# Order of the fillers and placing of the cross-attention weight splits in the last self-attention turn

A Trainium2 kernel in raw Bass, reviewed for correctness before it was run.

## The reference

~~~python
import numpy as np
import jax
import jax.numpy as jnp
def _softmax(x, axis=-1):
    return jax.nn.softmax(x, axis=axis)
def _gelu(x):
    return jax.nn.gelu(x, approximate=True)
def _silu(x):
    return jax.nn.silu(x)
def _sigmoid(x):
    return jax.nn.sigmoid(x)
def _layernorm(x, axis=-1, eps=1e-05):
    m = jnp.mean(x, axis=axis, keepdims=True)
    v = jnp.var(x, axis=axis, keepdims=True)
    return (x - m) / jnp.sqrt(v + eps)
def _scatter_add(tgt, idx, src, axis=0):
    return tgt.at[idx].add(src)
def _segment_sum(src, seg, n):
    return jax.ops.segment_sum(src, seg, n)
kernel_name = 'mk_decoder_postln_d1_seqx_r4_9bbc1a'
def setup_inputs(seed: int=0):
    np.random.seed(seed)
    _w = jnp.asarray
    def _rec_inputs():
        import jax
        import jax.numpy as jnp
        _rk = jax.random.key(seed)
        x = 7.22e-05 + 1 * jax.random.normal(jax.random.fold_in(_rk, 1), (8, 256, 512), jnp.float32)
        _lenS = 256 - jax.random.randint(jax.random.fold_in(_rk, 7), (8,), 0, max(1, 256 // 4) + 1, jnp.int32)
        _lenS2 = 256 - jax.random.randint(jax.random.fold_in(_rk, 8), (8,), 0, max(1, 256 // 4) + 1, jnp.int32)
        _ctx_512P = jax.random.normal(jax.random.fold_in(_rk, 11), (8, 16, 128), jnp.float32)
        _ctx_512c = jax.random.dirichlet(jax.random.fold_in(_rk, 511), 0.3 * jnp.ones((16,), jnp.float32), (8, 256))
        _ctx_512t = jnp.einsum('bsk,bkd->bsd', _ctx_512c, _ctx_512P)
        _ctx_512t = _ctx_512t * jax.lax.rsqrt(jnp.mean(jnp.square(_ctx_512t)) + 1e-12) * 0.953939
        ctx_512 = -0.000514642 + 1.00011 * (_ctx_512t + 0.3 * jax.random.normal(jax.random.fold_in(_rk, 611), (8, 256, 128), jnp.float32))
        return (x, ctx_512)
    x, ctx_512 = _rec_inputs()
    def _L0_attn_setup():
        import math
        import jax, jax.numpy as jnp
        import numpy as np
        N_EMBD = 512
        N_HEAD = 16
        N_KV_HEAD = 4
        HEAD_DIM = N_EMBD // N_HEAD
        GROUP = N_HEAD // N_KV_HEAD
        key = jax.random.key(seed)
        ks = jax.random.split(key, 6)
        B, T = (2, 512)
        s = 1.0 / math.sqrt(N_EMBD)
        x = jax.random.normal(ks[0], (B, T, N_EMBD), dtype=jnp.float32)
        Wq = jax.random.normal(ks[1], (N_EMBD, N_HEAD * HEAD_DIM), dtype=jnp.float32) * s
        Wk = jax.random.normal(ks[2], (N_EMBD, N_KV_HEAD * HEAD_DIM), dtype=jnp.float32) * s
        Wv = jax.random.normal(ks[3], (N_EMBD, N_KV_HEAD * HEAD_DIM), dtype=jnp.float32) * s
        Wo = jax.random.normal(ks[4], (N_EMBD, N_EMBD), dtype=jnp.float32) * s
        return {'x': x, 'Wq': Wq, 'Wk': Wk, 'Wv': Wv, 'Wo': Wo}
    _L0_attn_all = _L0_attn_setup()
    _L0_attn_in = {k: v for k, v in _L0_attn_all.items() if k in ('Wq', 'Wk', 'Wv', 'Wo')}
    del _L0_attn_all
    def _L0_xattn_setup():
        import jax, jax.numpy as jnp
        import numpy as np
        B, S, H, NH, L = (2, 512, 512, 16, 128)
        HD = H // NH
        key = jax.random.key(seed)
        k1, k2, k3, k4, k5 = jax.random.split(key, 5)
        scale = 0.02
        return {'q': jax.random.normal(k1, (B, S, H), dtype=jnp.float32), 'latent_kv': jax.random.normal(k2, (B, S, L), dtype=jnp.float32), 'Wq': jax.random.normal(k3, (H, H), dtype=jnp.float32) * scale, 'Wkv_expand': jax.random.normal(k4, (2 * H, L), dtype=jnp.float32) * scale, 'Wout': jax.random.normal(k5, (H, H), dtype=jnp.float32) * scale}
    _L0_xattn_all = _L0_xattn_setup()
    _L0_xattn_in = {k: v for k, v in _L0_xattn_all.items() if k in ('Wq', 'Wkv_expand', 'Wout')}
    del _L0_xattn_all
    def _L0_ffn_setup():
        import jax, jax.numpy as jnp
        import numpy as np
        import math
        B, S, D = (2, 512, 512)
        P = 4
        PW = 2
        L = 2
        STD = 0.02
        EPS = 1e-05
        def _layer_norm(x, g, b):
            m = jnp.mean(x, axis=-1, keepdims=True)
            v = jnp.mean(jnp.square(x - m), axis=-1, keepdims=True)
            return (x - m) * jax.lax.rsqrt(v + EPS) * g + b
        key = jax.random.key(seed)
        ks = jax.random.split(key, 16)
        n = lambda k, shape: jax.random.normal(k, shape, dtype=jnp.float32) * STD
        inp = {'x': jax.random.normal(ks[0], (B, S, D), dtype=jnp.float32), 'amp_w': n(ks[1], (D, D)), 'amp_b': jnp.zeros((D,), jnp.float32), 'ph_w': n(ks[2], (D, D)), 'ph_b': jnp.zeros((D,), jnp.float32), 'ent_w': n(ks[3], (L, D, P * D)), 'ent_b': jnp.zeros((L, P * D), jnp.float32), 'ent_pw': n(ks[4], (L, P * D, D)), 'ent_pb': jnp.zeros((L, D), jnp.float32), 'path_w': n(ks[5], (L, PW, D, D)), 'path_b': jnp.zeros((L, PW, D), jnp.float32), 'phase': jax.random.normal(ks[6], (L, PW, D), dtype=jnp.float32), 'ln3_g': jnp.ones((L, D), jnp.float32), 'ln3_b': jnp.zeros((L, D), jnp.float32), 'ln4_g': jnp.ones((L, D), jnp.float32), 'ln4_b': jnp.zeros((L, D), jnp.float32)}
        return inp
    _L0_ffn_all = _L0_ffn_setup()
    _L0_ffn_in = {k: v for k, v in _L0_ffn_all.items() if k in ('amp_w', 'amp_b', 'ph_w', 'ph_b', 'ent_w', 'ent_b', 'ent_pw', 'ent_pb', 'path_w', 'path_b', 'phase', 'ln3_g', 'ln3_b', 'ln4_g', 'ln4_b')}
    del _L0_ffn_all
    return {'x': x, 'ctx_512': ctx_512, 'L0_attn_Wq': _L0_attn_in['Wq'], 'L0_attn_Wk': _L0_attn_in['Wk'], 'L0_attn_Wv': _L0_attn_in['Wv'], 'L0_attn_Wo': _L0_attn_in['Wo'], 'L0_xattn_Wq': _L0_xattn_in['Wq'], 'L0_xattn_Wkv_expand': _L0_xattn_in['Wkv_expand'], 'L0_xattn_Wout': _L0_xattn_in['Wout'], 'L0_ffn_amp_w': _L0_ffn_in['amp_w'], 'L0_ffn_amp_b': _L0_ffn_in['amp_b'], 'L0_ffn_ph_w': _L0_ffn_in['ph_w'], 'L0_ffn_ph_b': _L0_ffn_in['ph_b'], 'L0_ffn_ent_w': _L0_ffn_in['ent_w'], 'L0_ffn_ent_b': _L0_ffn_in['ent_b'], 'L0_ffn_ent_pw': _L0_ffn_in['ent_pw'], 'L0_ffn_ent_pb': _L0_ffn_in['ent_pb'], 'L0_ffn_path_w': _L0_ffn_in['path_w'], 'L0_ffn_path_b': _L0_ffn_in['path_b'], 'L0_ffn_phase': _L0_ffn_in['phase'], 'L0_ffn_ln3_g': _L0_ffn_in['ln3_g'], 'L0_ffn_ln3_b': _L0_ffn_in['ln3_b'], 'L0_ffn_ln4_g': _L0_ffn_in['ln4_g'], 'L0_ffn_ln4_b': _L0_ffn_in['ln4_b']}
def reference(x, ctx_512, L0_attn_Wq, L0_attn_Wk, L0_attn_Wv, L0_attn_Wo, L0_xattn_Wq, L0_xattn_Wkv_expand, L0_xattn_Wout, L0_ffn_amp_w, L0_ffn_amp_b, L0_ffn_ph_w, L0_ffn_ph_b, L0_ffn_ent_w, L0_ffn_ent_b, L0_ffn_ent_pw, L0_ffn_ent_pb, L0_ffn_path_w, L0_ffn_path_b, L0_ffn_phase, L0_ffn_ln3_g, L0_ffn_ln3_b, L0_ffn_ln4_g, L0_ffn_ln4_b):
    import jax
    import jax.numpy as jnp
    def _L0_attn_ref(x, Wq, Wk, Wv, Wo):
        import math
        import jax, jax.numpy as jnp
        import numpy as np
        N_EMBD = 512
        N_HEAD = 16
        N_KV_HEAD = 4
        HEAD_DIM = N_EMBD // N_HEAD
        GROUP = N_HEAD // N_KV_HEAD
        B, T, _ = x.shape
        q = (x @ Wq).reshape(B, T, N_HEAD, HEAD_DIM).transpose(0, 2, 1, 3)
        k = (x @ Wk).reshape(B, T, N_KV_HEAD, HEAD_DIM).transpose(0, 2, 1, 3)
        v = (x @ Wv).reshape(B, T, N_KV_HEAD, HEAD_DIM).transpose(0, 2, 1, 3)
        k = jnp.repeat(k, GROUP, axis=1)
        v = jnp.repeat(v, GROUP, axis=1)
        scale = 1.0 / math.sqrt(HEAD_DIM)
        att = jnp.einsum('bhqd,bhkd->bhqk', q, k) * scale
        causal = jnp.tril(jnp.ones((T, T), dtype=bool))
        att = jnp.where(causal[None, None], att, -jnp.inf)
        att = jax.nn.softmax(att, axis=-1)
        y = jnp.einsum('bhqk,bhkd->bhqd', att, v)
        y = y.transpose(0, 2, 1, 3).reshape(B, T, N_EMBD)
        return y @ Wo
    def _L0_xattn_ref(q, latent_kv, Wq, Wkv_expand, Wout):
        import jax, jax.numpy as jnp
        import numpy as np
        B, S, H, NH, L = (2, 512, 512, 16, 128)
        HD = H // NH
        b, sq, _ = q.shape
        sk = latent_kv.shape[1]
        qp = q @ Wq.T
        kv = latent_kv @ Wkv_expand.T
        k, v = jnp.split(kv, 2, axis=-1)
        qh = qp.reshape(b, sq, NH, HD).transpose(0, 2, 1, 3)
        kh = k.reshape(b, sk, NH, HD).transpose(0, 2, 1, 3)
        vh = v.reshape(b, sk, NH, HD).transpose(0, 2, 1, 3)
        inv_sqrt_d = 1.0 / jnp.sqrt(jnp.float32(HD))
        scores = jnp.einsum('bhqd,bhkd->bhqk', qh, kh) * inv_sqrt_d
        causal = jnp.tril(jnp.ones((sq, sk), dtype=bool))
        scores = jnp.where(causal, scores, jnp.finfo(scores.dtype).min)
        attn = jax.nn.softmax(scores, axis=-1)
        out = jnp.einsum('bhqk,bhkd->bhqd', attn, vh)
        out = out.transpose(0, 2, 1, 3).reshape(b, sq, H)
        return out @ Wout.T
    def _L0_ffn_ref(x, amp_w, amp_b, ph_w, ph_b, ent_w, ent_b, ent_pw, ent_pb, path_w, path_b, phase, ln3_g, ln3_b, ln4_g, ln4_b):
        import jax, jax.numpy as jnp
        import numpy as np
        import math
        B, S, D = (2, 512, 512)
        P = 4
        PW = 2
        L = 2
        STD = 0.02
        EPS = 1e-05
        def _layer_norm(x, g, b):
            m = jnp.mean(x, axis=-1, keepdims=True)
            v = jnp.mean(jnp.square(x - m), axis=-1, keepdims=True)
            return (x - m) * jax.lax.rsqrt(v + EPS) * g + b
        amp = jax.nn.sigmoid(x @ amp_w + amp_b)
        ph = jnp.tanh(x @ ph_w + ph_b) * math.pi
        h = (jnp.cos(ph) + jnp.sin(ph)) * amp
        for l in range(L):
            e = h @ ent_w[l] + ent_b[l]
            ent = e @ ent_pw[l] + ent_pb[l]
            h = _layer_norm(h + ent, ln3_g[l], ln3_b[l])
            t = jnp.einsum('bsd,pdf->pbsf', h, path_w[l]) + path_b[l][:, None, None, :]
            mod = jnp.cos(phase[l]) + jnp.sin(phase[l])
            interf = jnp.sum(t * mod[:, None, None, :], axis=0)
            h = _layer_norm(h + interf, ln4_g[l], ln4_b[l])
        return h
    x = _layernorm(x + _L0_attn_ref(x, L0_attn_Wq, L0_attn_Wk, L0_attn_Wv, L0_attn_Wo), axis=-1)
    x = _layernorm(x + _L0_xattn_ref(x, ctx_512, L0_xattn_Wq, L0_xattn_Wkv_expand, L0_xattn_Wout), axis=-1)
    x = _layernorm(x + _L0_ffn_ref(x, L0_ffn_amp_w, L0_ffn_amp_b, L0_ffn_ph_w, L0_ffn_ph_b, L0_ffn_ent_w, L0_ffn_ent_b, L0_ffn_ent_pw, L0_ffn_ent_pb, L0_ffn_path_w, L0_ffn_path_b, L0_ffn_phase, L0_ffn_ln3_g, L0_ffn_ln3_b, L0_ffn_ln4_g, L0_ffn_ln4_b), axis=-1)
    return x
_drawn_inputs = setup_inputs
def setup_inputs(seed=0):
    import zlib
    import numpy as np
    out = dict(_drawn_inputs(seed))
    spreads = {'L0_ffn_amp_b': (0.0, 0.1),
     'L0_ffn_ph_b': (0.0, 0.1),
     'L0_ffn_ent_b': (0.0, 0.1),
     'L0_ffn_ent_pb': (0.0, 0.1),
     'L0_ffn_path_b': (0.0, 0.1),
     'L0_ffn_ln3_g': (1.0, 0.2),
     'L0_ffn_ln3_b': (0.0, 0.1),
     'L0_ffn_ln4_g': (1.0, 0.2),
     'L0_ffn_ln4_b': (0.0, 0.1)}
    factors = {'L0_xattn_Wq': 21.679}
    for name, (base, spread) in spreads.items():
        noise = np.random.default_rng([zlib.crc32(name.encode()), seed]).standard_normal(out[name].shape)
        drawn = base * np.exp(spread * noise) if base else spread * noise
        out[name] = jnp.asarray(drawn.astype(out[name].dtype))
    for name, factor in factors.items():
        out[name] = (out[name] * factor).astype(out[name].dtype)
    return out
~~~

## The kernel before

This version passed the check below.

Parts that the change does not touch are left out, as marked.

~~~python
from contextlib import ExitStack
import concourse.bass as bass
from concourse import mybir
F32 = mybir.dt.float32
F32R = mybir.dt.float32r
BF16 = mybir.dt.bfloat16
ALU = mybir.AluOpType
ACT = mybir.ActivationFunctionType
AX = mybir.AxisListType
P = 128
B, S, D = 8, 256, 512
L = 128
NH, HD = 16, 32
NKV = 4
KT = D // P
TT = S // P
HG = P // HD
NG = NH // HG
EW = 4 * D
ET = EW // P
NL, NP = 2, 2
BT = 4
NB = B * S // (BT * P)
EPS = 1e-5
SCALE = HD ** -0.5
MASKED = -1e30
SQRT_HALF = 0.5 ** 0.5
PI = 3.141592653589793
N_COLS = 2 * KT + 2 * (2 * NL - 1) * KT
MOD_LINKS = 12
KV = NKV * HD
OFF_K = 0
OFF_V = OFF_K + KT * KV
OFF_Q = OFF_V + KT * KV
OFF_WO = OFF_Q + KT * D
W_ATT = OFF_WO + KT * D
OFF_CKV, OFF_CQ, OFF_COUT = 0, OFF_Q, OFF_WO
OFF_AMP, OFF_PH = 0, KT * D
OFF_ENT = [0, 2 * KT * D]
OFF_PATH = [KT * D, 3 * KT * D]
W_FFN = 4 * KT * D
# ... lines 42 to 86 left out
def wait_alone(eng, sem, value, s_passed):
    eng.wait_ge(sem, value)
    eng.sem_inc(s_passed, 1)
def split_products(t, out, lhs, rhs, kts, first=True, last=True):
    for n, k in enumerate(kts):
        for m, (a, b) in enumerate(((0, 0), (0, 1), (1, 0))):
            ins = t.matmul(out, lhs(a, k), rhs(b, k), start=first and n == 0 and m == 0,
                           stop=last and n == len(kts) - 1 and m == 2, skip_group_check=True)
    return ins
def build(nc, A):
    with ExitStack() as whole:
        def sem(name):
            return whole.enter_context(nc.semaphore(name))
        def sb(ctx, name, shape, dt=F32):
            return ctx.enter_context(nc.sbuf_tensor(name, shape, dt))
        banks = [whole.enter_context(nc.psum_tensor(f"bank{i}", [P, 512], F32)) for i in range(8)]
        ident = sb(whole, "ident", [P, P])
        with ExitStack() as over:
            zone_raw = sb(over, "zone_raw", [P, 2 * 2 * KT * D])
        zone = sb(whole, "zone", [P, 2 * 2 * KT * D], F32R)
        xb0 = sb(whole, "xb0", [P, BT, D])
        s_const, s_passed = sem("s_const"), sem("s_passed")
        with ExitStack() as over:
            ffn = FeedForward(whole, over, sb, sem, A, zone, xb0, s_passed)
        attention = attention_phase(nc, whole, sb, sem, A, banks, zone, zone_raw, xb0, ident, s_const, s_passed, ffn)
        begin, *feed_forward = ffn_phase(sem, A, banks, zone, ident, s_passed, ffn, *attention[5:])
        with nc.Block() as block:
            @block.sync
            def _(q):
                for part in (attention[0], feed_forward[0]):
                    part(q)
            @block.gpsimd
            def _(g):
                begin(g)
                for part in (attention[1], feed_forward[1]):
                    part(g)
            @block.scalar
            def _(s):
                for part in (attention[2], feed_forward[2]):
                    part(s)
            @block.vector
            def _(v):
                for part in (attention[3], feed_forward[3]):
                    part(v)
            @block.tensor
            def _(t):
                for part in (attention[4], feed_forward[4]):
                    part(t)
class Turn:
    def __init__(self, before, own, after, base, r=None, stride=0, last=False):
        self.last = last
        self.before, self.own, self.after = before, own, after
        self.base, self.r, self.stride = base, r, stride
        self.par = base % 2
        self.unit, self.units = 0, 0
    def lin(self, per, off=0):
        const = per * self.base + off
        return const if self.r is None else self.r * (per * self.stride) + const
    def groups(self, first, per=1, off=0):
        return self.lin(per * NG, per * (first + 1) + off)
    def steps(self):
        return NG if self.own else 2
    def copied_by_scalar(self):
        return (0,) if self.own == "self" else (0, 1)
    def scored(self, i):
        return self.own is not None
    def turned(self, i):
        return i > 0 if self.before is None else (self.own is not None or i == 0)
    def closed(self, i):
        return i > 1 if self.before is None else (self.own is not None or i < 2)
    def group_kind(self, i):
        return self.own if i >= 0 else self.before
    def fillers(self, i):
        own, after = self.own, self.after
        wo = {"self": "wo", "cross": "wout", None: None}[self.before]
        U, out = ("fu", None), [[], [], [], []]
        if own == "self":
            out[0] += [("vt", 0), ("sq", 2), ("sq", 3)] if wo else [("sv", 1), ("sq", 3)]
            if after == "self" and wo:
                out[1] += [("sk", 0), ("sv", 0)]
                out[2] += [(wo, 0), ("sq", 0)]
                out[3] += [(wo, 1), ("sq", 1)]
            elif after == "self":
                out[1] += [("sk", 0), ("vt", 0)]
                out[2] += [("sq", 0), ("sv", 0)]
                out[3] += [("sq", 1)]
            else:
                out[1] += [("x1t", 0), ("x1t", 1), ("wo", 0)]
                out[2] += [("cq", 0), ("ck", 0), ("wo", 1), ("sp", 0)]
                out[3] += [("cq", 1), ("ck", 1), ("sp", 1)]
        elif own == "cross" and after:
            out[0] += [U, U, ("cq", 2), U] if wo != "wo" else [("cq", 2), ("cq", 3), ("sp", 2), U, U]
            if wo == "wo":
                out[1] += [("sp", 3), U, U, ("wo", 0), ("cv", 0), ("cv", 1), ("x1t", 0), U, U, ("x1t", 1), ("sp", 4)]
                out[2] += [U, ("wo", 1), ("ck", 0), ("sp", 5), U, ("cq", 0)]
                out[3] += [U, ("cq", 1), U, ("ck", 1)]
            else:
                out[1] += [U, ("cq", 3), U, ("cv", 0), ("cv", 1), ("x1t", 0), ("x1t", 1)]
                out[2] += [U, ("wout", 0), ("ck", 0), U, ("cq", 0)]
                out[3] += [U, ("wout", 1), U, ("cq", 1), ("ck", 1)] + ([("xt", 0), ("xt", 1)] if self.last else [])
        elif own == "cross":
            out[0] += [("cq", 2), ("cq", 3), ("gs", 0), ("gs", 1)]
            out[1] += [("cv", 0), ("wout", 0), ("cv", 1), ("gs", 2), ("gs", 3), ("gs", 4)]
            out[2] += [("xt", 2), ("xt", 3), ("wout", 1), ("gs", 5), ("gs", 6), ("gs", 7)]
            out[3] += [("ph", 0), ("amp", 0)]
        else:
            out[0] += [("ph", 1), ("amp", 1)]
            out[1] += [("ph", 2), ("amp", 2), ("wout", 0), ("wout", 1), ("eb", 0), ("eb", 1), ("ph", 3), ("amp", 3)]
        n, placed = self.unit, [name for slot in out for name in slot]
        for j, slot in enumerate(out):
            told = []
            for name in slot:
                if name != U:
                    told.append(name)
                    continue
                told.append(("fu", n))
                row = {1: n // 4 * 2 + 3, 3: n // 4 * 2 + 4}.get(n % 4, NL * ET)
                if row < NL * ET and ("sp", row) not in placed:
                    told.append(("sp", row))
                n += 1
            out[j] = told
        self.units = n - self.unit
        return out[i]
    def borrowed(self, i, j, n):
        if not self.own:
            return {(0, 0): 0, (0, 1): 1, (1, 0): 2, (1, 1): 0, (1, 4): T_BANKS[0], (1, 5): T_BANKS[1], (1, 6): 1, (1, 7): 2}.get((i, j))
        if n < 3:
            return None
        if self.own == "self" and self.after == "cross" and i == 2:
            return O_BANK if j == 2 else None
        if self.after is None and i == 1:
            return O_BANK if j == 2 else None
        unit = {2: 1 if n > 3 else None, 4: 2 if n > 6 else None}.get(j)
        return O_BANK if j == 1 else unit and T_BANKS[(UNITS_OF_STEP * (i - 1) + unit) % 2]
    def borrowed_unit(self, name):
        i, bank = self.slot[name], R_BANKS[self.at[name][0]]
        return next(u for u in (1, 2) if bank == T_BANKS[(UNITS_OF_STEP * (i - 1) + u) % 2])
    def products(self):
        return [item for i in range(self.steps()) for item in self.fillers(i) if item[0] not in NO_PRODUCT]
NO_PRODUCT = ("sp", "gs")
GATES = ("ph", "amp")
BY_VECTOR = ("eb",)
UNITS_OF_STEP = 3
PROLOGUE = [("sk", 0), ("sq", 0), ("sq", 1), ("sq", 2)]
SPLIT = ("sk", "sq", "ck", "cq", "x1t", "xt")
STACKED = ("sk", "sq", "ck", "cq")
P_BANKS = (3, 4)
T_BANKS, O_BANK = (5, 6), 7
S_BANKS = (0, 1, 2)
R_BANKS = P_BANKS + T_BANKS + (O_BANK,) + S_BANKS
class Products:
    def __init__(self, full, drained, s_hi):
        self.full, self.drained, self.s_hi = full, drained, s_hi
        self.made, self.split, self.turns_taken = [0] * len(R_BANKS), 0, 0
    def turn(self, turns):
        rounds = 1 if turns[0].r is None else turns[0].rounds
        made, split, taken = list(self.made), self.split, self.turns_taken
        for t in turns:
            t.at, t.hi_at, t.slot, t.past = {}, {}, {}, []
            for i in range(t.steps()):
                t.past.append(list(self.made))
                names = [name for name in t.fillers(i) if name[0] not in NO_PRODUCT]
                for j, name in enumerate(names):
                    t.slot[name] = i
# ... lines 251 to 294 left out
LOADS = 3 * 16
def attention_phase(nc, ctx, sb, sem, A, banks, zone, zone_raw, acc, ident, s_const, s_passed, ffn):
# ... lines 297 to 306 left out
    RR = 3
    raw = sb(ctx, "raw", [P, RR, 2, D])
    PW = S // 2 + S
    UNITS = "ABC"
# ... lines 311 to 321 left out
    GR = 2 * RR
# ... lines 323 to 326 left out
    WQ = 16
    WROWS = KT * P // WQ
# ... lines 329 to 366 left out
    pr = Products([sem(f"s1_full{i}") for i in range(len(R_BANKS))], [sem(f"s1_drained{i}") for i in range(len(R_BANKS))], sem("s1_hi"))
    pro = Turn(None, None, "self", -1)
    pro.at, pro.hi_at, pro.slot = {}, {}, {}
    for name in PROLOGUE:
        pr.count(pro.at, pro.hi_at, name)
    first = Turn(None, "self", "self", 0)
    selfs = [Turn("self", "self", "self", 1), Turn("self", "self", "self", 2)]
    last_self = Turn("self", "self", "cross", B - 1)
    first_cross = Turn("self", "cross", "cross", B)
    crosses = [Turn("cross", "cross", "cross", n, last=n == 2 * B - 2) for n in range(B + 1, 2 * B - 1)]
    last_cross = Turn("cross", "cross", None, 2 * B - 1)
    flush = Turn("cross", None, None, 2 * B)
    ROUNDS = (B - 2) // 2
    unit_at, unit_turn = 0, {}
    for ts in ([first], selfs, [last_self], [first_cross], *([t] for t in crosses), [last_cross], [flush]):
        for t in ts:
            if len(ts) == 2:
                t.r, t.rounds, t.stride = 0, ROUNDS, 2
            t.unit = unit_at
            t.fillers(0)
            unit_at += t.units
            for i in range(t.steps()):
                unit_turn.update({name[1]: t for name in t.fillers(i) if name[0] == "fu"})
        pr.turn(ts)
    assert unit_at == 2 * ET * NL
    def every_turn(eng, body):
        body(first)
        with eng.Fori(0, ROUNDS) as r:
            for t in selfs:
                t.r = r
                body(t)
        body(last_self)
        body(first_cross)
        for t in crosses:
            body(t)
        body(last_cross)
        body(flush)
    U = len(UNITS)
    raw_at, w_raw = 0, {}
    tiles = zone[:, :].rearrange("p (k h z d) -> p k h z d", k=4, h=2, z=2)
    gates = zone[:, :].rearrange("p (h c) -> p h c", h=2)
    for n, width in (("w_k", KT * KV), ("w_q", KT * D), ("w_v", KT * KV), ("w_o", KT * D)):
        w_raw[n] = zone_raw[:, raw_at:raw_at + width]
        raw_at += width
    s_wraw = {n: sem(f"s_raw_{n}") for n in w_raw}
    PARKED = 2 + KT
    PARKING = [2 * 4 * D + 2 * D, 2 * 4 * D + 3 * D] + [KT * KV + n * D for n in range(KT)]
    PARKED_FREE = 2
    modb = zone_raw[:, 3 * 4 * D:4 * 4 * D].rearrange("p (n d) -> p n d", n=NL * NP)
    s_wring = [sem(f"s_wring{i}") for i in range(PARKED + 2)]
    def piece_home(n):
        if n < PARKED:
            return zone_raw[:, PARKING[n]:PARKING[n] + D], s_wring[n], 16
        return x1b[:, n % 2, :], s_wring[PARKED + n % 2], 16 * ((n - PARKED) // 2 + 1)
    def gate_piece(g):
        return (g + OFF_PH // D) % (2 * KT)
    def piece_of(n):
        name, k, _ = CROSS_PIECES[n]
        return A[name][:, k * D:(k + 1) * D] if name == "w_ckv" else A[name][k * P:(k + 1) * P, :]
    s_whi, s_wlo, s_plo = sem("s_whi"), sem("s_wlo"), sem("s_plo")
    def by_columns(tile, i):
        return tile.rearrange("p (k n) -> p k n", k=KT)[:, :, i * P:(i + 1) * P]
    def by_rows(n, off):
        return [(n, [W(h, off + c, D) for h in range(2)], w_raw[n][:, c:c + D]) for c in range(0, w_raw[n].shape[1], D)]
    SELF_PIECES = by_rows("w_k", OFF_K) + [("w_q", [by_columns(w_q[:, h, :], i) for h in range(2)], by_columns(w_raw["w_q"], i)) for i in range(KT)] + \
                  by_rows("w_v", OFF_V) + by_rows("w_o", OFF_WO)
    CROSS_PIECES = [("w_ckv", 0, OFF_CKV)] + [("w_cq", c, OFF_CQ + c * D) for c in range(KT)] + [("w_ckv", 1, OFF_CKV + D)] + \
                   [("w_cout", c, OFF_COUT + c * D) for c in range(KT)]
    KEYS, QUERIES, VALUES, OUTPUTS = 1, 1 + KT, 2 + KT, 2 + 2 * KT
    C_KEYS, C_QUERIES, C_VALUES, C_OUTPUTS = OUTPUTS + 1, OUTPUTS + 1 + KT, OUTPUTS + 2 + KT, OUTPUTS + 2 + 2 * KT
    BY_GPSIMD = range(C_KEYS, C_QUERIES)
    def split_at(t, i, early):
        if t is first and i >= 2 and not early:
            return VALUES + 2 * (i - 2), VALUES + 2 * (i - 1)
        if t is last_self:
            return {(0, False): (OUTPUTS, C_KEYS + 2), (1, False): (C_KEYS + 2, C_QUERIES), (2, True): (C_QUERIES, C_VALUES)}.get((i, early), (0, 0))
        if t is first_cross and i >= 2 and not early:
            return C_VALUES + 2 * (i - 2), C_VALUES + 2 * (i - 1)
        return 0, 0
    if True:
        def sync(q):
            xT_of = A["xT"].rearrange("(k p) (b s) -> b p k s", p=P, b=B)
            ctx_of = A["ctxT"].rearrange("p (b s) -> b p s", b=B)
            x_of, x1_of, x2_of = (A[n].rearrange("b (t p) d -> b p t d", p=P) for n in ("x", "x1", "x2"))
            def load_weights(n):
                k = w_raw[n].shape[1] // A[n].shape[1]
                q.dma_start(w_raw[n].rearrange("p (k n) -> p k n", k=k), A[n].rearrange("(k p) n -> p k n", p=P)).then_inc(s_wraw[n], 16)
            def load_piece(n):
                if n >= PARKED + 2:
                    wait_alone(q, s_wlo, OUTPUTS + n - 2 + 1, s_passed)
                home, s_home, _ = piece_home(n)
                q.dma_start(home, piece_of(n)).then_inc(s_home, 16)
            def load_row(row):
                if row >= RR:
                    wait_alone(q, s_flo, row - RR + 1, s_passed)
                    wait_alone(q, s_fb, row - RR + 1, s_passed)
                l, kt = divmod(row, ET)
                for z, n in enumerate(("ent_wT", "ent_pw")):
                    q.dma_start(raw[:, row % RR, z, :], A[n][l, kt * P:(kt + 1) * P, :]).then_inc(s_fraw[row % RR], 16)
            def load_gate(g):
                if g < GR:
                    wait_alone(q, s_flo, NL * ET, s_passed)
                    wait_alone(q, s_fb, NL * ET, s_passed)
                else:
                    wait_alone(q, s_glo, g - GR + 1, s_passed)
                w, c = divmod(gate_piece(g), KT)
                q.dma_start(gate_raw[:, g % GR, :], A["gate_w"][w, c * P:(c + 1) * P, :]).then_inc(s_graw[g % GR], 16)
            def sum_out(t, n):
                l, m = n // (ET // 2 * KT), n % KT
                pr.wait_drained(q, t, ("fu", n))
                q.sem_inc(s_passed, 1)
                q.dma_start(A["fd"][l, 0][:, m, :], acc[:, m, :]).then_inc(s_fd[m], 16)
                if m == KT - 1:
                    wait_alone(q, s_fb, ET * (l + 1), s_passed)
                    q.dma_start(A["fd"][l, 0][:, KT, :], bias_sums[l]).then_inc(s_fd[KT], 16)
            def path_index(t):
                return t.par, (t.base // 2 if t.r is None else t.r + t.base // 2)
            def load_path(t):
                wait_alone(q, s_pst, t.lin(16), s_passed)
                l, k = path_index(t)
                q.dma_start(pair, A["path_w"][l][k]).then_inc(s_pw, 16)
            def store_path(t):
                wait_alone(q, s_pc, t.lin(1, 1), s_passed)
                l, k = path_index(t)
                q.dma_start(A["fd"][l, 1].rearrange("p k d -> k p d")[k], pair[:, 0, :]).then_inc(s_pst, 16)
            q.dma_start(xT_raw, xT_of[0]).then_inc(s_xT, 16)
            load_weights("w_k")
            load_weights("w_q")
            for l in range(NL):
                rows = slice(l * WROWS, (l + 1) * WROWS)
                q.dma_start(waves[rows, :].rearrange("r (w q) -> r w q", w=NP), A["phase"][l * NP * KT:(l + 1) * NP * KT, :].rearrange("(w k) (g q) -> (k g) w q", w=NP, q=WQ)).then_inc(s_phase, 16)
            load_weights("w_v")
            for l in range(NL):
                q.dma_start(path_rows[l * WROWS:(l + 1) * WROWS, :].rearrange("r (w q) -> r w q", w=NP), A["path_b"][l].rearrange("w (r q) -> r w q", q=WQ)).then_inc(s_pb, 16)
            def store(t):
                wait_alone(q, s_norm, t.lin(TT), s_passed)
                to = x1_of[t.lin(1, -1)] if t.before == "self" else x2_of[t.lin(1, -1 - B)]
                q.dma_start(to, xres[:, :, :]).then_inc(s_xo, 16)
                if t.r is not None:
                    wait_alone(q, s_xo, t.lin(16), s_passed)
            def stack_q(t, name, n):
                kind, i = name
                pr.wait_drained(q, t, name)
                q.sem_inc(s_passed, 1)
                if n.base > 0:
                    wait_alone(q, s_S, n.lin(U * NG, U * (i + 1 - NG)), s_passed)
                for row, part in enumerate((0, 1, 0)):
                    q.dma_start(q3[row:K3:3, i, :, :].bitcast(F32), stage[:, i, part, :].bitcast(F32)).then_inc(s_qst[i], 16)
            def stack_k(t, name, n):
                kind, i = name
                pr.wait_drained(q, t, name)
                q.sem_inc(s_passed, 1)
                if kind == "sk" and n.base > 1:
                    wait_alone(q, s_S, n.lin(U * NG, -U * NG), s_passed)
                if kind == "ck":
                    wait_alone(q, s_S, n.lin(U * NG, U * (2 * i + 2 - NG)), s_passed)
                for row, part in enumerate((0, 0, 1)):
# ... lines 524 to 530 left out
            def stack(t, name):
                n = t if name[0] in ("sq", "cq") and name[1] >= 2 and t is not pro else next_turn(t)
                if name[0] in ("sk", "ck"):
                    stack_k(t, name, n)
                elif name[0] in ("sq", "cq"):
                    stack_q(t, name, n)
            for name in PROLOGUE:
# ... lines 538 to 541 left out
            def body(t):
# ... lines 543 to 621 left out
                for i in range(t.steps()):
                    for name in t.fillers(i):
                        if name[0] == "sp":
                            if name[1] == 0:
                                store_path(t)
# ... lines 627 to 640 left out
        def gpsimd(g):
# ... lines 642 to 659 left out
            HALF = D // 2
            halves = (slice(0, HALF), slice(HALF, D))
            def piece_lo(n):
                off, src = CROSS_PIECES[n - OUTPUTS][2], piece_home(n - OUTPUTS)[0]
                g.wait_ge(s_whi, n + 1)
                for c in halves:
                    ins = g.tensor_tensor(W(1, off + c.start, HALF), src[:, c], W(0, off + c.start, HALF).bitcast(F32), ALU.subtract)
                ins.then_inc(s_plo, 1)
            def body(t):
# ... lines 669 to 713 left out
                for i in range(t.steps()):
# ... lines 715 to 723 left out
                    for name in t.fillers(i):
                        if name[0] in ("wo", "wout"):
                            rstd_of(name)
                        elif name[0] == "sp":
                            row_lo(name[1])
                    if t.own == "self" and i == (1 if t is last_self else 3 if t is first else 2):
# ... lines 730 to 739 left out
            M = 1.5 * 2 ** 23
# ... lines 741 to 757 left out
        def scalar(s):
            def weights(first, last):
                for n in range(first, last):
                    if n < OUTPUTS:
                        name, (to, _), src = SELF_PIECES[n]
                        s.wait_ge(s_wraw[name], 16)
                    else:
                        m = n - OUTPUTS
                        to, (src, s_home, value) = W(0, CROSS_PIECES[m][2], D), piece_home(m)
                        s.wait_ge(s_home, value)
                    s.activation(to, src, ACT.Copy).then_inc(s_whi, 1)
            def hi(t, name, out, scale=1.0):
                pr.wait_full(s, t, name)
                src = pr.tile(t, name, banks)[:, 0:512 if len(out.shape) == 3 else out.shape[1]]
# ... lines 772 to 774 left out
            def values(t, name, out):
                pr.wait_full(s, t, name)
                pr.drain(t, name, s.activation(out, pr.tile(t, name, banks)[:, 0:out.shape[1]], ACT.Copy))
            def projection(t, name):
                kind, i = name
                if kind in ("sq", "cq"):
                    uses = t.lin(LOADS, LOADS if i < 2 else 0)
                    if t.base > 0 or (i < 2 and t.base == 0):
                        s.wait_ge(s_qst[i], uses)
                    hi(t, name, stage[:, i, 0, :], SCALE)
                elif kind == "sk":
                    if t.base >= 0:
                        s.wait_ge(s_kst, t.lin(LOADS, LOADS))
                    hi(t, name, kstage[:, 0, 0:S])
                elif kind == "ck":
                    s.wait_ge(s_kst, t.lin(2 * LOADS, LOADS * (B + i) - 2 * LOADS * (B - 1)))
                    hi(t, name, kstage[:, 0, :])
# ... lines 792 to 795 left out
                elif kind == "cv":
                    values(t, name, cv[:, i, :])
                elif kind == "sp":
                    row_hi(i)
                elif kind == "gs":
# ... lines 801 to 805 left out
            def row_hi(row):
                if row == 0:
                    s.wait_ge(s_wlo, OUTPUTS + PARKED)
                if row == 3:
                    s.wait_ge(s_pc, B)
# ... lines 811 to 815 left out
            def gate(m):
# ... lines 817 to 820 left out
                pr.drain(t_ph, ("ph", m), ffn.phase(s, m, pr.tile(t_ph, ("ph", m), banks)))
# ... lines 822 to 824 left out
                pr.drain(t_amp, ("amp", m), ffn.amplitude(s, m, pr.tile(t_amp, ("amp", m), banks)))
# ... lines 826 to 838 left out
            def body(t):
# ... lines 840 to 872 left out
                for i in range(t.steps()):
                    step(i)
                    weights(*split_at(t, i, True))
                    for name in t.fillers(i):
                        if name[0] not in GATES + BY_VECTOR:
                            projection(t, name)
                    if t is first_cross and i == 2:
                        pr.wait_full(s, t, ("wo", TT - 1))
                    weights(*split_at(t, i, False))
                    if t is last_cross and i == NG - 1:
                        s.preload_act_table_set("silu_and_others")
# ... lines 884 to 895 left out
        def vector(v):
            def weights(first, last):
                for n in range(first, last):
                    if n < OUTPUTS:
                        _, (hi, to), src = SELF_PIECES[n]
                    else:
                        (hi, to), src = (W(h, CROSS_PIECES[n - OUTPUTS][2], D) for h in range(2)), piece_home(n - OUTPUTS)[0]
                    if n in BY_GPSIMD:
                        continue
# ... lines 905 to 910 left out
            def lo(t, name, hi, out, scale=1.0):
                pr.wait_hi(v, t, name)
                src = pr.tile(t, name, banks)[:, 0:512 if len(out.shape) == 3 else out.shape[1]]
# ... lines 914 to 916 left out
            def projection(t, name):
                kind, i = name
                if kind in ("sq", "cq"):
                    lo(t, name, stage[:, i, 0, :], stage[:, i, 1, :], SCALE)
                elif kind == "sk":
                    lo(t, name, kstage[:, 0, 0:S], kstage[:, 1, 0:S])
                elif kind == "ck":
                    lo(t, name, kstage[:, 0, :], kstage[:, 1, :])
                elif kind == "x1t":
# ... lines 926 to 930 left out
                elif kind == "eb":
                    pr.wait_full(v, t, name)
                    pr.drain(t, name, v.tensor_tensor(ffn.bias[:, 2 * i, :], pr.tile(t, name, banks)[:, :], ffn.ent_bias[:, i, :], ALU.add))
# ... lines 934 to 937 left out
                elif kind == "sv":
                    pr.wait_full(v, t, name)
                    pr.drain(t, name, v.tensor_copy(vT, pr.tile(t, name, banks)[:, 0:S]))
                    pr.wait_drained(v, t, name)
                    v.sem_inc(s_vT, 1)
                elif kind == "vt":
                    pr.wait_full(v, t, name)
                    pr.drain(t, name, v.tensor_copy(sv[:, t.par, :, :], pr.tile(t, name, banks)[:, 0:S].rearrange("p (t k) -> p t k", t=TT)))
                elif kind == "sp":
                    row_bias(i)
                elif kind == "fu":
# ... lines 949 to 961 left out
            def add_unit(t, name):
# ... lines 963 to 965 left out
                if chunk == 0:
                    if l:
                        v.wait_ge(s_fd[m], 16 * l)
                    ins = v.tensor_copy(acc[:, m, :], pr.tile(t, name, banks)[:, :])
                else:
                    pr.wait_drained(v, unit_turn[n - KT], ("fu", n - KT))
                    ins = v.tensor_tensor(acc[:, m, :], pr.tile(t, name, banks)[:, :], acc[:, m, :], ALU.add)
# ... lines 973 to 980 left out
            def body(t):
# ... lines 982 to 1015 left out
                def add_and_measure(name):
# ... lines 1017 to 1020 left out
                    ins = v.tensor_tensor(xres[:, i, :], pr.tile(t, name, banks)[:, :], xres[:, i, :], ALU.add)
# ... lines 1022 to 1034 left out
                for i in range(t.steps()):
# ... lines 1036 to 1039 left out
                    if ready and not (t is last_self and i == 2):
                        normalise(*ready)
                        ready = None
                    weights(*split_at(t, i, True))
                    for name in t.fillers(i):
                        if name[0] in ("wo", "wout"):
                            done, ready = ready, add_and_measure(name)
                            if done:
# ... lines 1048 to 1050 left out
                    if ready and i == t.steps() - 1:
                        normalise(*ready)
                    weights(*split_at(t, i, False))
                    if t is flush and i == 0:
                        ffn.half_columns(v)
# ... lines 1056 to 1062 left out
        def tensor(t_):
            def free(t, name):
                pr.wait_free(t_, t, name)
                i, bank = t.slot.get(name, 0), R_BANKS[t.at[name][0]]
                if bank in T_BANKS and t.own and (t.before or i > 0):
                    t_.wait_ge(s_cp[t.borrowed_unit(name)], t.groups(i - 1))
# ... lines 1069 to 1072 left out
            def feature_major(t, name, w, src, kts, at=0):
                free(t, name)
                pr.filled(t, name, split_products(t_, pr.tile(t, name, banks)[:, 0:S], w, src, kts))
            def token_major(t, name, src, w, kts, width):
                free(t, name)
                pr.filled(t, name, split_products(t_, pr.tile(t, name, banks)[:, 0:width], src, w, kts))
            def weight(off, h, row, first_, n):
                return W(h, off + row * D + first_, n)
            def project_out(t, name, off):
# ... lines 1082 to 1086 left out
                pr.filled(t, name, split_products(t_, pr.tile(t, name, banks)[:, :], lambda h, c: oT[:, par, h, c, i * P:(i + 1) * P],
                                                  lambda h, c: weight(off, h, c, 0, D), range(KT)))
            def fused(t, name):
# ... lines 1090 to 1095 left out
                bank = pr.tile(t, name, banks)
                ins = split_products(t_, bank[:, :], lambda h, k: tiles[:, (row + k) % 4, h, 0, cols],
                                     lambda h, k: tiles[:, (row + k) % 4, h, 1, :], range(2), last=not starts)
                if starts:
                    ins = t_.matmul(bank[:, cols], ident[:, :], ident[:, :], start=False, stop=True, skip_group_check=True)
                pr.filled(t, name, ins)
            def projection(t, name):
# ... lines 1103 to 1114 left out
                elif kind == "vt":
                    t_.wait_ge(s_vT, t.lin(1, 1))
                    free(t, name)
                    for u in range(TT):
                        ins = t_.transpose(pr.tile(t, name, banks)[:, u * KV:(u + 1) * KV], vT[:, u * P:(u + 1) * P], ident[:, :])
                    pr.filled(t, name, ins)
                elif kind in ("sq", "cq"):
                    par, off = nxt if i < 2 or t is pro else own, OFF_Q if kind == "sq" else OFF_CQ
                    if kind == "cq" and i == 0:
                        for u in range(TT):
                            pr.wait_drained(t_, t, ("x1t", u))
                    feature_major(t, name, lambda h, c: weight(off, h, c, i * P, P), lambda h, c: xT[:, par, h, c, :], range(KT))
                elif kind == "ck":
# ... lines 1128 to 1130 left out
                    for g in (0, 1):
                        ins = split_products(t_, pr.tile(t, name, banks)[:, g * S:(g + 1) * S], lambda h, c: weight(OFF_CKV, h, 0, (2 * i + g) * P, P),
# ... lines 1133 to 1136 left out
                elif kind == "fu":
                    fused(t, name)
                elif kind == "wo":
                    project_out(t, name, OFF_WO)
                elif kind == "wout":
                    project_out(t, name, OFF_COUT)
                elif kind == "x1t":
# ... lines 1144 to 1146 left out
                    for c in range(KT):
                        ins = t_.transpose(pr.tile(t, name, banks)[:, c * P:(c + 1) * P], x1b[:, i, c * P:(c + 1) * P], ident[:, :])
                    pr.filled(t, name, ins)
                elif kind == "xt":
# ... lines 1151 to 1156 left out
                    for c in range(KT):
                        ins = t_.transpose(pr.tile(t, name, banks)[:, c * P:(c + 1) * P], src[:, c * P:(c + 1) * P], ident[:, :])
                    pr.filled(t, name, ins)
                elif kind == "eb":
# ... lines 1161 to 1163 left out
                    pr.filled(t, name, t_.matmul(pr.tile(t, name, banks)[:, :], ffn.ones[:, :], ffn.sums[:, i, :], start=True, stop=True))
                elif kind in GATES:
# ... lines 1166 to 1170 left out
                    pr.filled(t, name, gate_products(t_, pr.tile(t, name, banks), gates, xT, kind, i))
# ... lines 1172 to 1176 left out
            def body(t):
# ... lines 1178 to 1188 left out
                def scores(i, u, kh, qh):
# ... lines 1190 to 1194 left out
                    for c, j in enumerate(heads):
                        ins = t_.matmul(bank[:, c * width:(c + 1) * width], qh[:, j, at:at + P], kh[:, j, 0:width], start=c == 0, stop=c == len(heads) - 1, skip_group_check=True)
                    ins.then_inc(s_S, 1)
                def transposes(i, u):
# ... lines 1199 to 1209 left out
                def outputs(i):
# ... lines 1211 to 1225 left out
                    for kt in range(2):
                        for j in range(HG):
                            v_ = cv[:, kt, HD * (HG * g + j):HD * (HG * g + j + 1)] if own == "cross" else sv[:, par, kt, HD * j:HD * (j + 1)]
                            t_.matmul(bank[HD * j:HD * (j + 1), kt * P:S], v_, probT[:, j, kt * S:S + kt * P],
                                      start=kt == 0, stop=kt == 1, skip_group_check=True)
                    t_.wait_ge(s_wide, n)
                    for qt in range(TT):
                        ins = t_.transpose(bank[:, S + qt * P:S + (qt + 1) * P], rwide[:, i % 2, qt, :], ident[:, :])
                    ins.then_inc(s_O, 1)
                for i in range(t.steps()):
# ... lines 1236 to 1244 left out
                    for name in t.fillers(i):
                        if t is last_self and name == ("ck", 0):
                            t_.wait_ge(s_wlo, C_KEYS)
                        if t is last_self and name == ("cq", 0):
                            t_.wait_ge(s_plo, len(BY_GPSIMD))
                        if t is first_cross and name == ("cv", 0):
                            t_.wait_ge(s_wlo, C_VALUES)
                        if name in (("wo", 0), ("wout", 0)):
                            t_.wait_ge(s_wlo, OUTPUTS if name[0] == "wo" else C_OUTPUTS)
                        if name[0] not in NO_PRODUCT:
                            projection(t, name)
# ... lines 1256 to 1268 left out
def ffn_order(last):
    UN = 2 * NL * BT
# ... lines 1271 to 1379 left out
def ffn_phase(sem, A, banks, zone, ident, s_passed, ffn, scores_free, stored):
    UN = 2 * NL * BT
# ... lines 1382 to 1398 left out
    LN = UN + BT
    NORMS = list(range(UN - BT + 1)) + [u for i in range(BT - 1) for u in (UN + i, UN - BT + i + 1)] + [UN + BT - 1]
    LAST_NORMS = list(range(UN - BT + 2)) + [u for i in range(BT - 2) for u in (UN + i, UN - BT + i + 2)] + [UN + BT - 2, UN + BT - 1]
    norms = [NORMS] * (NB - 1) + [LAST_NORMS]
    number = [{u: n + 1 for n, u in enumerate(order)} for order in norms]
    BY_GPSIMD = BT // 2
    plan_pro = Plan(full, drained)
    BANKS = T_BANKS + (O_BANK,) + P_BANKS + S_BANKS
# ... lines 1407 to 1420 left out
    def shift(s, k):
        c = 2 * KT + 2 * KT * s + KT + k
        return cols[:, c:c + 1]
    if True:
        def sync(q):
            x2_of = A["x2"].rearrange("(n b) (t p) d -> n p (b t) d", p=P, b=BT // TT)
# ... lines 1427 to 1670 left out
def layout(inputs):
# ... lines 1672 to 1677 left out
    wckv = a["xattn_Wkv_expand"].T
    wo = a["attn_Wo"].reshape(NKV, NH // NKV, HD, D).transpose(1, 0, 2, 3).reshape(D, D)
    col = lambda v: v.reshape(-1, P).T
    g3, b3, g4, b4 = (a[f"ffn_{n}"] for n in ("ln3_g", "ln3_b", "ln4_g", "ln4_b"))
    return {
# ... lines 1683 to 1687 left out
        "w_q": c(wq),
        "w_o": c(wo),
        "w_cq": c(heads_inside(a["xattn_Wq"].T)),
        "w_ckv": c(np.concatenate([heads_inside(wckv[:, :D]), wckv[:, D:]], axis=1)),
# ... lines 1692 to 1704 left out
def kernel(**inputs):
    import concourse.bacc as bacc
    from concourse.bass_utils import run_bass_kernel_spmd
    nc = bacc.Bacc("TRN2", target_bir_lowering=False, num_devices=1)
    arrays = layout(inputs)
    A = {n: nc.dram_tensor(f"in_{n}", v.shape, mybir.dt.from_np(v.dtype), kind="ExternalInput").ap() for n, v in arrays.items()}
    A["out"] = nc.dram_tensor("out", (B, S, D), F32, kind="ExternalOutput").ap()
    for n, shape in (("x1", (B, S, D)), ("x2", (B, S, D)), ("fd", (NL, 2, P, KT + 1, D)), ("mod", (NL, NP, KT, P)), ("path_bias", (NL, D))):
        A[n] = nc.dram_tensor(n, shape, F32, kind="Internal").ap()
# ... lines 1714 to 1717 left out
~~~

## The change

In the last self-attention turn, before cross attention begins, the second output projection of the previous batch is moved to the front of step 2. Its residual add and statistics can then start earlier, ahead of the first cross query and key projections. The split of the cross value weights into high and low parts moves from the start of step 2 to the end of step 3, because the first product that reads those weights is `("cv", 0)` in the next turn. This should take split work on ScalarE and VectorE out of a crowded step.

~~~diff
--- before.py
+++ after.py
@@ -171,9 +171,9 @@
                 out[2] += [("sq", 0), ("sv", 0)]
                 out[3] += [("sq", 1)]
             else:
                 out[1] += [("x1t", 0), ("x1t", 1), ("wo", 0)]
-                out[2] += [("cq", 0), ("ck", 0), ("wo", 1), ("sp", 0)]
+                out[2] += [("wo", 1), ("cq", 0), ("ck", 0), ("sp", 0)]
                 out[3] += [("cq", 1), ("ck", 1), ("sp", 1)]
         elif own == "cross" and after:
             out[0] += [U, U, ("cq", 2), U] if wo != "wo" else [("cq", 2), ("cq", 3), ("sp", 2), U, U]
             if wo == "wo":
@@ -438,9 +438,9 @@
     def split_at(t, i, early):
         if t is first and i >= 2 and not early:
             return VALUES + 2 * (i - 2), VALUES + 2 * (i - 1)
         if t is last_self:
-            return {(0, False): (OUTPUTS, C_KEYS + 2), (1, False): (C_KEYS + 2, C_QUERIES), (2, True): (C_QUERIES, C_VALUES)}.get((i, early), (0, 0))
+            return {(0, False): (OUTPUTS, C_KEYS + 2), (1, False): (C_KEYS + 2, C_QUERIES), (3, False): (C_QUERIES, C_VALUES)}.get((i, early), (0, 0))
         if t is first_cross and i >= 2 and not early:
             return C_VALUES + 2 * (i - 2), C_VALUES + 2 * (i - 1)
         return 0, 0
     if True:
~~~

## The check

The check is the build for the chip, then a run in the instruction-level simulator with its race detector on. The run must end, and the outputs must be finite and agree with the reference within bounds. The ways it can end:

A. it passes
B. a data race: two accesses to the same memory (SBUF, PSUM or DRAM) that nothing orders, a PSUM bank conflict among them
C. a semaphore race: a wait that different increments can meet, or an increment or clear that is not ordered with a wait and can change what the wait sees
D. deadlock or hang: instructions wait on each other for ever, whether the build finds the cycle, the simulator stops, or the run times out
E. NaN or inf turns up in an output or on the way
F. wrong values: finite, but they differ from the reference by more than the check allows
G. a read of memory that was never written or still holds another tile's data, or an access out of bounds
H. the build refuses the kernel: no space, an operand or instruction that the hardware rules do not allow, or a check of the builder such as low-precision accumulation
I. the chip stops the program with an error

## The review, before the run

**Piece numbers.** With `KT` = 4, `OUTPUTS` = 10, `C_KEYS` = 11, `C_QUERIES` = 15 and `C_VALUES` = 16. Piece 10 is the cross key weight, 11 to 14 are the query weights (`BY_GPSIMD`), 15 is the value weight and 16 to 19 are the output weights. The edit moves `weights(15, 16)` in `last_self` from `(2, True)`, ahead of the step 2 fillers, to `(3, False)`, behind the step 3 fillers. `scalar` and `vector` both take this from `split_at`.

**Who needs piece 15.**
- `("cv", 0)` in `first_cross` waits `t_.wait_ge(s_wlo, C_VALUES)`, which is 16. That is one turn later and still satisfiable.
- `("sp", 0)` also needs it and stays in `out[2]` of `last_self`. On ScalarE it runs `row_hi(0)`, which begins `s.wait_ge(s_wlo, OUTPUTS + PARKED)`. `PARKED` = 2 + `KT` = 6, so this wait is also for 16. It protects the parked pieces in `zone_raw` before FFN rows overwrite that memory.

**Count of `s_wlo` at that wait.** VectorE raises `s_wlo` for each low part, and GpSimd raises only `s_plo`. The four query pieces must be credited to `s_wlo` somewhere in the omitted lines, since `C_OUTPUTS` = 20 was reached before the change. Even with all four credited, pieces 0 to 14 give at most 15. The sixteenth count is piece 15's own.

**Who can supply it.** VectorE's low part of piece 15 subtracts the high part. That high part is `s.activation(to, src, ACT.Copy).then_inc(s_whi, 1)` in `scalar`'s `weights`. The visible GpSimd twin waits `g.wait_ge(s_whi, n + 1)`, and VectorE needs the same bound of 16.

ScalarE's body for a step is `step(i)`, the early weights, the fillers, then the late weights. In step 2 it reaches `row_hi(0)` with `s_whi` = 15 and stops. The activation that would raise `s_whi` to 16 is now behind that wait in the same in-order stream, at the end of step 3. VectorE's copy of the call is in its own step 3 and could not proceed without ScalarE in any case. The cycle is ScalarE `s_wlo >= 16`, VectorE piece 15, ScalarE piece 15. Nothing else increments either semaphore. In the old placement the activation came just before the fillers of the same step, so the wait could be met.

**Filler order and banks.** Step 2 still has three products, so `borrowed` still returns `O_BANK` for `j == 2`. That product is now `("ck", 0)` instead of `("wo", 1)`. `ck` fills 512 columns, one whole bank. Borrowing the output bank for a split product has a precedent: `("cq", 3)` at `j == 1` of step 0 in `first_cross`. Waits go by name through `pr`, so they follow the new assignment, though part of `free` is omitted.

**Other waits of step 2.**
- `("ck", 0)` needs `s_wlo >= 11`, given by piece 10 at the end of step 0.
- `("cq", 0)` needs `s_plo >= 4`. Pieces 11 to 14 have their high parts by the end of step 1.
- `("wo", 1)` needs `s_wlo >= 10`, long past.
- The deferred normalise of `("wo", 0)` still runs in VectorE's filler loop, right after `add_and_measure` of `("wo", 1)`.

**Storage of piece 15.** It overwrites the old value weights at `OFF_V`. `last_self` has no `sv` filler, so the later write is safe. Shapes, dtypes, operands and numerics do not change.

**Least trust.** `("sp", 0)` in step 2 against the value split in step 3. A race on the newly borrowed bank is a small remaining possibility, as some bank code is not shown.

A 2%, B 2%, C 1%, D 93%, E 0.5%, F 0.5%, G 0.5%, H 0.5%, I 0%.

Forecast: D.

## The result

The version deadlocked.

~~~text
DeadlockException: Deadlock detected!
simulate(): machine quiescent with 48 timeline(s) still parked — deadlock:
  core 0 I-1473: parked on SemWait { wait: SyncWait { sync_type: semaphore, id: 127, ant_name: Some("s_fhi"), wait_mode: sem_ge_imm, wait_value: Some(1), wait_reg: None }, receive_overhead_ns: 35 }
  core 0 I-1474: parked on DeviceAcquire { device: Engine { engine: Pool, component: WAIT_STAGE }, role: OTHER, parts: DeviceParts { mask: 65535, mode: 0 } }
  core 0 I-1475: parked on DeviceAcquire { device: Engine { engine: Pool, component: WAIT_STAGE }, role: OTHER, parts: DeviceParts { mask: 65535, mode: 0 } }
  core 0 I-1476: parked on DeviceAcquire { device: Engine { engine: Pool, component: WAIT_STAGE }, role: OTHER, parts: DeviceParts { mask: 65535, mode: 0 } }
  core 0 I-1478: parked on DeviceAcquire { device: Engine { engine: Pool, component: WAIT_STAGE }, role: OTHER, parts: DeviceParts { mask: 65535, mode: 0 } }
  core 0 I-3076: parked on SemWait { wait: SyncWait { sync_type: semaphore, id: 221, ant_name: Some("s_wlo"), wait_mode: sem_ge_imm, wait_value: Some(16), wait_reg: None }, receive_overhead_ns: 4 }
  core 0 I-364: parked on SemWait { wait: SyncWait { sync_type: semaphore, id: 200, ant_name: Some("s1_drained1"), wait_mode: sem_ge_imm, wait_value: Some(33), wait_reg: None }, receive_overhead_ns: 0 }
  core 0 I-5288: parked on SemWait { wait: SyncWait { sync_type: semaphore, id: 174, ant_name: Some("s_T"), wait_mode: sem_ge_imm, wait_value: Some(93), wait_reg: None }, receive_overhead_ns: 7 }
  core 0 I-5290: parked on DeviceAcquire { device: Engine { engine: DVE, component: WAIT_STAGE }, role: OTHER, parts: DeviceParts { mask: 65535, mode: 0 } }
  core 0 I-5292: parked on DeviceAcquire { device: Engine { engine: DVE, component: WAIT_STAGE }, role: OTHER, parts: DeviceParts { mask: 65535, mode: 0 } }
  core 0 I-5294: parked on DeviceAcquire { device: Engine { engine: DVE, component: WAIT_STAGE }, role: OTHER, parts: DeviceParts { mask: 65535, mode: 0 } }
  core 0 I-5296: parked on DeviceAcquire { device: Engine { engine: DVE, component: WAIT_STAGE }, role: OTHER, parts: DeviceParts { mask: 65535, mode: 0 } }
  core 0 I-8801: parked on DeviceAcquire { device: Engine { engine: PE, component: WAIT_STAGE }, role: OTHER, parts: DeviceParts { mask: 65535, mode: 0 } }
  core 0 I-8801: parked on SemWait { wait: SyncWait { sync_type: semaphore, id: 175, ant_name: Some("s_cpA"), wait_mode: sem_ge_imm, wait_value: Some(31), wait_reg: None }, receive_overhead_ns: 29 }
[cut]
~~~

## The repair

A later version passed the same check. Against the failing version:

~~~diff
--- before.py
+++ after.py
@@ -166,20 +166,20 @@
                 out[1] += [("sk", 0), ("sv", 0)]
                 out[2] += [(wo, 0), ("sq", 0)]
                 out[3] += [(wo, 1), ("sq", 1)]
             elif after == "self":
                 out[1] += [("sk", 0), ("vt", 0)]
                 out[2] += [("sq", 0), ("sv", 0)]
                 out[3] += [("sq", 1)]
             else:
                 out[1] += [("x1t", 0), ("x1t", 1), ("wo", 0)]
-                out[2] += [("wo", 1), ("cq", 0), ("ck", 0), ("sp", 0)]
-                out[3] += [("cq", 1), ("ck", 1), ("sp", 1)]
+                out[2] += [("wo", 1), ("cq", 0), ("ck", 0)]
+                out[3] += [("sp", 0), ("cq", 1), ("ck", 1), ("sp", 1)]
         elif own == "cross" and after:
             out[0] += [U, U, ("cq", 2), U] if wo != "wo" else [("cq", 2), ("cq", 3), ("sp", 2), U, U]
             if wo == "wo":
                 out[1] += [("sp", 3), U, U, ("wo", 0), ("cv", 0), ("cv", 1), ("x1t", 0), U, U, ("x1t", 1), ("sp", 4)]
                 out[2] += [U, ("wo", 1), ("ck", 0), ("sp", 5), U, ("cq", 0)]
                 out[3] += [U, ("cq", 1), U, ("ck", 1)]
             else:
                 out[1] += [U, ("cq", 3), U, ("cv", 0), ("cv", 1), ("x1t", 0), ("x1t", 1)]
                 out[2] += [U, ("wout", 0), ("ck", 0), U, ("cq", 0)]
@@ -433,19 +433,19 @@
     CROSS_PIECES = [("w_ckv", 0, OFF_CKV)] + [("w_cq", c, OFF_CQ + c * D) for c in range(KT)] + [("w_ckv", 1, OFF_CKV + D)] + \
                    [("w_cout", c, OFF_COUT + c * D) for c in range(KT)]
     KEYS, QUERIES, VALUES, OUTPUTS = 1, 1 + KT, 2 + KT, 2 + 2 * KT
     C_KEYS, C_QUERIES, C_VALUES, C_OUTPUTS = OUTPUTS + 1, OUTPUTS + 1 + KT, OUTPUTS + 2 + KT, OUTPUTS + 2 + 2 * KT
     BY_GPSIMD = range(C_KEYS, C_QUERIES)
     def split_at(t, i, early):
         if t is first and i >= 2 and not early:
             return VALUES + 2 * (i - 2), VALUES + 2 * (i - 1)
         if t is last_self:
-            return {(0, False): (OUTPUTS, C_KEYS + 2), (1, False): (C_KEYS + 2, C_QUERIES), (3, False): (C_QUERIES, C_VALUES)}.get((i, early), (0, 0))
+            return {(0, False): (OUTPUTS, C_KEYS + 2), (1, False): (C_KEYS + 2, C_QUERIES), (2, False): (C_QUERIES, C_VALUES)}.get((i, early), (0, 0))
         if t is first_cross and i >= 2 and not early:
             return C_VALUES + 2 * (i - 2), C_VALUES + 2 * (i - 1)
         return 0, 0
     if True:
         def sync(q):
             xT_of = A["xT"].rearrange("(k p) (b s) -> b p k s", p=P, b=B)
             ctx_of = A["ctxT"].rearrange("p (b s) -> b p s", b=B)
             x_of, x1_of, x2_of = (A[n].rearrange("b (t p) d -> b p t d", p=P) for n in ("x", "x1", "x2"))
             def load_weights(n):
~~~

## Which parts matter

Each of these was run through the same check:

- only the part of the repair at lines 175 to 176 (from `out[2] += [("wo", 1), ("cq", 0), ("ck", 0), ("sp", 0)]`) of the failing version: deadlocked, as before
- only the part of the repair at lines 442 to 442 (from `return {(0, False): (OUTPUTS, C_KEYS + 2), (1, False): (C_KEYS + 2, C_`) of the failing version: deadlocked, as before

## Why

**The fault.** A wait on ScalarE stands, in ScalarE's own instruction stream, ahead of work without which it cannot be met. Two lines decide this together:
- `out[2] += [("wo", 1), ("cq", 0), ("ck", 0), ("sp", 0)]` keeps `("sp", 0)` in step 2 of `last_self`.
- `(3, False): (C_QUERIES, C_VALUES)` puts the split of piece 15 at the end of step 3.

**The numbers.** `KT` = 4 gives `OUTPUTS` = 10, `C_QUERIES` = 15 and `C_VALUES` = 16. The moved call is therefore `weights(15, 16)`, one piece. On ScalarE `("sp", 0)` runs `row_hi(0)`, whose first line is `s.wait_ge(s_wlo, OUTPUTS + PARKED)`. With `PARKED` = 6 that is 16, so it needs piece 15's low part.

**Code order on ScalarE.** Each step runs `step(i)`, the early weights, the fillers, then the late weights.
- Waiter: `row_hi(0)`, in the fillers of step 2.
- Holder: the activation that makes the high part of piece 15 and raises `s_whi`, behind all the fillers of step 3.

The low part is the source minus that high part, as GpSimd's `piece_lo` shows for its pieces, so it cannot come first. Before the change the call sat at `(2, True)`, just ahead of the same fillers.

**The message.** One entry waits for `s_wlo` at 16.
- Of the waits printed above, TensorE's `t_.wait_ge(s_wlo, C_VALUES)` has the same value. PE, however, is parked on `s_cpA`.
- The waits of SyncE's piece loads begin at `n` = 8, which waits for 17.
- That leaves `row_hi(0)` on ScalarE. The number I-3076 fits too: it lies between the Pool and DVE entries, in the order in which `build` lists the engines.

The other entries fit as followers. Pool waits for `s_fhi` at 1; if that semaphore counts the rows' high parts, as its name suggests, none has been made. PE waits for `s_cpA` at 31, which is `t.groups(2)` for `last_self`: 4·7 + 3. `copied_by_scalar` gives unit 0 of a self turn to ScalarE. DVE waits for `s_T` at 93, which is 3·31. VectorE is therefore held up through PE, apparently before it reaches piece 15.

**The repair.** It moves the split to `(2, False)`, the end of step 2, and `("sp", 0)` to the front of step 3. ScalarE then makes piece 15's high part before it reaches `row_hi(0)`. VectorE's late weights of step 2 can make the low part.

Neither half of this repair is enough alone, and the runs of parts show it:
- With only the filler line, `("sp", 0)` at the front of step 3 still precedes a split at the end of step 3. It deadlocked.
- With only the split line, the split at the end of step 2 still follows `("sp", 0)` in step 2. It deadlocked.

This is a cure: the wait keeps its value, and its supplier now runs first. The repaired version keeps `("wo", 1)` at the front of step 2 and passes, so that reorder and the new user of `O_BANK` are not at fault. `sp` is in `NO_PRODUCT`, so moving it changes no product's position. Putting the split back at `(2, True)` and keeping the new filler order should also work; not run.

**Not settled.** The lines that credit the four GpSimd pieces to `s_wlo` are left out, as are the bodies of `step` and `transposes` and part of `free`. The exact instructions behind `s_fhi`, `s_cpA`, `s_T` and `s1_drained1` are inferred from their values or unknown.

## On a chip

It would hang on a chip too: ScalarE would wait for a count that only later work in its own stream makes possible. This rests on the code's order and on the Trainium skill, whose page "TensorE: Matmul & The Clock Gate" calls ScalarE's queue strict FIFO and whose page "Debugging Trainium Hangs" lists an unsatisfiable set of semaphore waits as a cause of hangs.

## The review in hindsight

The review named the cause and the right letter. The deciding step was to ask who else needs piece 15 besides `("cv", 0)`. It found `row_hi(0)` with its wait for 16, then laid out ScalarE's step in order: "The activation that would raise `s_whi` to 16 is now behind that wait in the same in-order stream". Both runs of parts bear this out.

One statement went further than the printed code. "Nothing else increments either semaphore" was written while the lines that credit the GpSimd pieces were left out. The cycle it gave, through ScalarE and VectorE, is enough for the deadlock. The message adds that VectorE was parked on `s_T` and PE on `s_cpA`, so VectorE was also held up, apparently on the way to its own share. Neither point changes the verdict.

The doubt about the borrowed bank is closed by the repaired version, which keeps that order of products and passes.

## What to carry to other kernels

When a step that raises a semaphore is moved later, list every wait whose value includes its count, including waits that guard reuse of memory and not only those of the data's reader. Turn each symbolic wait value into a number, and find which piece supplies the last count. Then place supplier and waiter in the program order of each engine: a wait that stands, on one in-order engine, ahead of work that its last count depends on, directly or through another engine, can never be met. A repair may move both ends, as here, where either of its two moves alone still deadlocked.
